# A change to a kernel

A Trainium2 kernel in raw Bass. Each change is traced through the code before it is run; then its result is given, and at the end why.

## The inputs

From the reference program:

~~~python
kernel_name = 'mk_audio_tower_d1_tok_audfeat512_r4_2a58a2'
~~~

The reference program's inputs, by name, type and shape:

~~~text
x: float32 [128, 750, 32]
L0_tok_W: float32 [512, 128]
L0_tok_b: float32 [128]
L0_attn_Wq: float32 [8, 128, 64]
L0_attn_Wk: float32 [8, 128, 64]
L0_attn_Wv: float32 [8, 128, 128]
L0_attn_Wlt: float32 [1024, 128]
L0_ffn_Wr: float32 [128, 8]
L0_ffn_br: float32 [8]
L0_ffn_W1: float32 [8, 128, 512]
L0_ffn_b1: float32 [8, 512]
L0_ffn_W2: float32 [8, 512, 128]
L0_ffn_b2: float32 [8, 128]
~~~

## The kernel

This version passes the check below. Parts that the changes do not touch are left out, as marked.

~~~python
from contextlib import ExitStack
import concourse.bass as bass
from concourse import mybir
ALU = mybir.AluOpType
ACT = mybir.ActivationFunctionType
F32 = mybir.dt.float32
F32R = mybir.dt.float32r
I32 = mybir.dt.int32
AX_X = mybir.AxisListType.X
P = 128
B, L, FEAT = 128, 750, 32
PATCH, STRIDE = 16, 8
S = (L - PATCH) // STRIDE + 1
D = 128
H, E = 8, 64
NE, FF = 8, 512
FC = FF // P
EPS = 1e-5
T = B * S
ROW = STRIDE * FEAT
NROW = S + 1
KC = ROW // P
GB = 4
NG = B // GB
GT = GB * S
HH = H // 2
UN = 2 * GB
LAG_T, LAG_M, LAG_V = 2, 3, 7
CT = 512
NCH = T // CT
RT = CT // P
NT = T // P
AC = H * D // P
ROWW = D + 4
ROOM = T + P
TILES = 2 * NT + NE
SPARE = TILES - 2 * NT
SORTED_ROWS = NE * ROOM + SPARE * P
Y_ROWS = 2 * T + (NE + SPARE) * P
RING = 8
LAG_H, LAG_R, LAG_Y = 1, 2, 3
SETUP = 8
FIN = 4
assert TILES % RING == 0 and T % CT == 0 and GT <= 512 and HH * S == GT and H * S * D == S * H * D
def at_least(eng, sem, value):
    if isinstance(value, int) and value <= 0:
        return
    eng.wait_ge(sem, value)
# ... lines 49 to 53 left out
def exists(g):
    return not isinstance(g, int) or 0 <= g < NG
def build(nc, x, tok_w, tok_b, wq, wk, wv, wlt, wr, br, w1, b1, w2, b2, out):
    ax_dram = nc.dram_tensor("ax_scratch", (T * H * D,), F32, kind="Internal").ap()
    h_dram = nc.dram_tensor("h_scratch", (D, T), F32, kind="Internal").ap()
    sorted_dram = nc.dram_tensor("sorted_scratch", (SORTED_ROWS, ROWW), F32, kind="Internal").ap()
# ... lines 60 to 63 left out
    with ExitStack() as ctx, nc.allow_non_contiguous_dma("biases once"):
        def sb(name, shape, dt=F32, stack=ctx):
            return stack.enter_context(nc.sbuf_tensor(name, shape, dt))
        def sem(name):
            return ctx.enter_context(nc.semaphore(name))
        ident = sb("ident", [P, P])
        center = sb("center", [P, P])
# ... lines 71 to 85 stand in the diff
        first = ExitStack()
        tokw = sb("tokw", [P, 2 * KC, D], stack=first)
        tokb = sb("tokb", [D, 1], stack=first)
# ... lines 89 to 92 left out
        b2_l = sb("b2_l", [1, NE * D], F32R, stack=first)
        xin = sb("xin", [NROW, 2, GB, ROW], stack=first)
# ... lines 95 to 102 stand in the diff
        xn = sb("xn", [S, 2, GB, D], stack=first)
        z = sb("z", [D, 2, GB, H, S], stack=first)
# ... lines 105 to 113 left out
        raw = sb("raw", [P, 4096], stack=first)
        first.close()
# ... lines 116 to 122 stand in the diff
        arow = sb("arow", [P, 2, RT, H * D], stack=second)
        hch = sb("hch", [D, 2, CT], stack=second)
        aT_h = sb("aT_h", [P, 2, CT], F32R, stack=second)
# ... lines 126 to 139 stand in the diff
        posf = sb("posf", [P, 2, RT], stack=second)
        posi = sb("posi", [P, 2, 2, RT], I32, stack=second)
        goal = sb("goal", [P, 2, RT], stack=second)
        trow = sb("trow", [P, 2, 2, RT, ROWW], stack=second)
# ... lines 144 to 152 left out
        whose = sb("whose", [1, TILES], stack=second)
# ... lines 154 to 163 left out
        ytok = sb("ytok", [P, 4, D], stack=third)
# ... lines 165 to 167 left out
        bank = [ctx.enter_context(nc.psum_tensor(f"bank{i}", [P, 512], F32)) for i in range(8)]
        front_ps, score_ps, probT_ps, mix_ps, val_ps = bank[0:2], bank[2:4], bank[4:6], bank[6], bank[7]
        turn_ps, proj_ps, tok_ps, res_ps, count_ps, hc_ps, var_ps = bank[0:2], bank[2], bank[3], bank[4], bank[5], bank[6], bank[7]
        xt_ps, hid_ps, back_ps, y_ps = bank[0], bank[1:3], bank[3:5], bank[5:7]
        ws_small, ws_tok, ws_qk, ws_v, ws_lt, ws_1, ws_2 = (sem(n) for n in (
            "ws_small", "ws_tok", "ws_qk", "ws_v", "ws_lt", "ws_1", "ws_2"))
        cs = sem("cs")
        qkT_done, qkT_kept, pair_done, pair_kept = (sem(n) for n in ("qkT_done", "qkT_kept", "pair_done", "pair_kept"))
# ... lines 176 to 183 stand in the diff
        score_done, peak_kept, cent_kept, exp_kept, total_kept, inv_kept = (sem(n) for n in (
            "score_done", "peak_kept", "cent_kept", "exp_kept", "total_kept", "inv_kept"))
        prob_kept, probT_done, probT_kept = sem("prob_kept"), sem("probT_done"), sem("probT_kept")
        mix_done, mix_kept, val_done, val_kept = (sem(n) for n in ("mix_done", "mix_kept", "val_done", "val_kept"))
        val_out = [sem("val_out0"), sem("val_out1")]
# ... lines 189 to 200 stand in the diff
        tile_in = [sem(f"tile_in{i}") for i in range(RING)]
        xt_done, xh_kept, xl_kept, goal_read = (sem(n) for n in ("xt_done", "xh_kept", "xl_kept", "goal_read"))
        hid_done, pre_kept, back_done, hidh_kept, hidl_kept, y_done, y_kept = (sem(n) for n in (
            "hid_done", "pre_kept", "back_done", "hidh_kept", "hidl_kept", "y_done", "y_kept"))
        y_out = [sem(f"y_out{i}") for i in range(4)]
# ... lines 206 to 209 left out
        mm = nc.tensor.matmul
# ... lines 211 to 244 left out
        def tiles(eng, step):
# ... lines 246 to 251 stand in the diff
            for sm, v in waits:
                at_least(nc.gpsimd, sm, v)
            nc.gpsimd.sem_inc(passed, 1)
# ... lines 255 to 304 left out
            def chunk(c, i, q, more):
                if not isinstance(c, int) or c + 2 < NCH:
                    load_a(c + 2, i + 1, q)
# ... lines 308 to 331 left out
        def _(pool):
            count = [0]
            def const(ins):
                count[0] += 1
                ins.then_inc(cs, 1)
                return count[0]
# ... lines 338 to 344 stand in the diff
            const(pool.affine_select(out=ident[:], in_=ident[:], compare_op=ALU.not_equal, fill=1.0, base=0,
# ... lines 346 to 360 left out
            def scale_prob(g, k):
                n = UN * g + k
                at_least(pool, inv_kept, n + 1)
                at_least(pool, exp_kept, n + 1)
# ... lines 365 to 381 stand in the diff
                    src = raw[:, sl]
# ... lines 383 to 394 stand in the diff
                        pool.wait_ge(split_12, state["w"])
# ... lines 396 to 416 left out
            LAID = laid[0]
            assert LAID == SETUP
            for k in range(SPARE):
# ... lines 420 to 431 stand in the diff
                        pool.indirect_dma_start(
                            out=sorted_dram, out_offset=bass.IndirectOffsetOnAxis(ap=posi[:, q, choice, r:r + 1], axis=0),
                            in_=trow[:, q, choice, r], in_offset=None).then_inc(scattered[q], 16)
            steps_second(pool, chunk)
            pool.wait_ge(table, 1)
            for half in (0, 1):
                pool.wait_ge(scattered[half], 16 * 2 * RT * ((NCH + 1 - half) // 2))
            for e in range(NE):
                row = pool.value_load(padi[0:1, e:e + 1], min_val=e * ROOM, max_val=e * ROOM + T)
                pool.dma_start(sorted_dram[bass.ds(row, P), :], blank[:, e]).then_inc(pads_in, 16)
# ... lines 442 to 456 left out
        def _(act):
# ... lines 458 to 464 stand in the diff
            act.wait_ge(cs, 9)
            act.wait_ge(split_b2, 2)
            act.dma_start(b2s[1:2, :].bitcast(F32), b2_l[:].bitcast(F32)).then_inc(b2_moved, 16)
# ... lines 468 to 471 left out
            def keep_h(g):
# ... lines 473 to 475 left out
                A(hT[:], front_ps[0][:, 0:GT], ACT.Identity, bias=tokb[:]).then_inc(h_kept, 1)
            def keep_sq(g):
# ... lines 478 to 487 stand in the diff
                at_least(act, xnl_kept, g)
                A(xn_h[:], xnT[:, q], ACT.Copy).then_inc(xnh_kept, 1)
            for c in range(KC):
# ... lines 491 to 497 stand in the diff
                if k == 0 and more:
                    for c in range(KC):
# ... lines 500 to 507 stand in the diff
                    half = h // HH
# ... lines 509 to 513 left out
                if exists(g):
                    n = UN * g + k
                    at_least(act, cent_kept, n + 1)
                    at_least(act, prob_kept, n - 1)
# ... lines 518 to 524 stand in the diff
                    n = UN * gt + kt
# ... lines 526 to 539 left out
            def keep_aTh(c, j):
# ... lines 541 to 543 left out
                A(aT_h[:, j % 2], turn_ps[j % 2][:], ACT.Copy).then_inc(aTh_kept, 1)
            def keep_sq2(c):
# ... lines 546 to 561 stand in the diff
                A(dst, res_ps[:].rearrange("p (r d) -> p r d", r=RT), ACT.Copy).then_inc(res_kept, 1)
            def keep_gapexp(c):
                at_least(act, gap_kept, c + 1)
                A(top[:, 3], top[:, 2], ACT.Exp).then_inc(gapexp_kept, 1)
            for j in range(AC):
                keep_aTh(0, j)
            def chunk(c, i, q, more):
                for j in range(AC):
                    if more:
                        keep_aTh(c + 1, j)
# ... lines 572 to 584 stand in the diff
                    at_least(act, xt_done, n + 1)
                    at_least(act, hid_done, n - 1)
                    A(x_h[:, q % 2], xt_ps[:, 0:P], ACT.Copy).then_inc(xh_kept, 1)
                m = n - LAG_R
                if is_tile(m):
# ... lines 590 to 604 stand in the diff
                sl = slice(c * CT, (c + 1) * CT) if isinstance(c, int) else bass.ds(c * CT, CT)
                act.dma_start(out[sl, :].rearrange("(r p) d -> p r d", p=P), osb[:, q]).then_inc(out_sent[q], 16)
# ... lines 607 to 610 left out
        def _(dve):
            V = nc.vector
            dve.wait_ge(ws_small, 4 * 16)
            V.tensor_copy(b2s[0:1, :], b2raw[:]).then_inc(split_b2, 1)
            dve.wait_ge(split_b2, 1)
# ... lines 616 to 621 stand in the diff
            dve.wait_ge(split_lt, 1)
# ... lines 623 to 626 left out
            for j in range(2):
                dve.wait_ge(pair_done, j + 1)
                src = bank[4 + j][:].rearrange("p (h d) -> p h d", h=4)
                V.tensor_copy(pair_h[:, 4 * j:4 * j + 4], src).then_inc(qkT_kept, 1)
                dve.wait_ge(qkT_kept, 5 + j)
# ... lines 632 to 644 stand in the diff
                V.tensor_copy(xn[:, q], front_ps[1][0:S, :].rearrange("t (b d) -> t b d", b=GB)).then_inc(xn_kept, 1)
            def keep_z(g, h, q):
                at_least(dve, z_done, H * g + h + 1)
# ... lines 648 to 658 stand in the diff
                    sc = score_ps[k % 2][0:S, 0:GT].rearrange("i (h j) -> i h j", h=HH)
# ... lines 660 to 663 left out
                    V.tensor_tensor(cent[:, k % 2], sc, peak[:, k % 2].unsqueeze(2).to_broadcast([S, HH, S]),
# ... lines 665 to 672 stand in the diff
                if exists(g):
                    at_least(dve, exp_kept, n + 1)
                    V.tensor_reduce(total[:, k % 2], expo[:, k % 2], AX_X, ALU.add).then_inc(total_kept, 1)
# ... lines 676 to 681 stand in the diff
                at_least(dve, aTh_kept, AC * c + j + 1)
# ... lines 683 to 685 left out
            def keep_h1(c, i, q):
# ... lines 687 to 689 left out
                else:
# ... lines 691 to 714 stand in the diff
                    link(c, V.tensor_tensor(key[:], eq[:], rank[:], ALU.mult))
                    link(c, V.tensor_reduce(kk, key[:], AX_X, ALU.max))
                    link(c, V.tensor_tensor(one[:], rank[:], wide(kk), ALU.is_equal))
                    if which == 0:
                        link(c, V.scalar_tensor_tensor(lg[:], one[:], -3.0e38, lg[:], ALU.mult, ALU.add))
                V.tensor_tensor(mask[:], one1[:], one2[:], ALU.add).then_inc(mask_kept, 1)
                V.tensor_tensor(top[:, 2], top[:, 1], top[:, 0], ALU.subtract).then_inc(gap_kept, 1)
# ... lines 722 to 744 left out
            def chunk(c, i, q, more):
                keep_h1(c, i, q)
# ... lines 747 to 756 stand in the diff
            steps_second(dve, chunk)
            done = [0]
            def then(ins):
                done[0] += 1
                ins.then_inc(route, 1)
                dve.wait_ge(route, NR * NCH + done[0])
# ... lines 763 to 772 left out
            for e in range(NE):
                then(V.tensor_scalar(past[:], tile_no[:], cum[:, e + 1:e + 2], None, ALU.is_ge))
# ... lines 775 to 785 stand in the diff
                    V.tensor_tensor(x_l[:, q % 2], xt_ps[:, 0:P], x_h[:, q % 2].bitcast(F32), ALU.subtract).then_inc(xl_kept, 1)
                m = n - LAG_H
                if is_tile(m):
# ... lines 789 to 795 stand in the diff
                    qm = (q - LAG_R) % RING
                    at_least(dve, hidh_kept, m + 1)
# ... lines 798 to 803 stand in the diff
                at_least(dve, out_sent[q], 16 * i)
                for choice, kept in ((0, sum1_kept), (1, sum2_kept)):
# ... lines 806 to 819 left out
        def _(pe):
# ... lines 821 to 855 left out
            def centre(g):
                at_least(pe, h_kept, g + 1)
# ... lines 858 to 864 stand in the diff
                    ins = nc.tensor.transpose(front_ps[1][0:S, b * D:(b + 1) * D], xnT[:, q, b * S:(b + 1) * S], ident[:])
                ins.then_inc(xn_done, 1)
            def make_z(g, h):
                if h == 0:
                    at_least(pe, xnh_kept, g + 1)
                    at_least(pe, xnl_kept, g + 1)
                if h == 1:
                    at_least(pe, xn_kept, g + 1)
                if h >= 2:
                    at_least(pe, z_kept, H * g + h - 1)
                three(front_ps[h % 2][:, 0:GT], pair_h[:, h], pair_l[:, h], xn_h[:], xn_l[:],
                      True, True).then_inc(z_done, 1)
            for c in range(KC):
                turn_x(0, c, 0, 0)
# ... lines 879 to 884 stand in the diff
            def step(g, k, i, q):
                more = exists(g + 1)
# ... lines 887 to 893 left out
                if more:
                    if k == 0:
                        turn_x(g + 1, 0, i + q, 1 - q)
                    if k == 1:
# ... lines 898 to 907 stand in the diff
                    at_least(pe, val_kept, H * gv + h)
                    mm(val_ps[:, 0:GT], wvs[:, h], mix[:, h], start=True, stop=True).then_inc(val_done, 1)
                if more:
                    if k == 0:
# ... lines 912 to 919 stand in the diff
                    at_least(pe, prob_kept, n + 1)
                    at_least(pe, probT_kept, n - 1)
                    for m in range(HH):
                        ins = nc.tensor.transpose(probT_ps[kt % 2][0:S, m * S:(m + 1) * S], prob[:, kt % 2, m], ident[0:S, 0:S])
                    ins.then_inc(probT_done, 1)
                gm, km = back(g, k, LAG_M)
                if exists(gm):
# ... lines 927 to 931 left out
                    mm(mix_ps[:, 0:GT], xn[:, qm, km % GB], probT[:, km % 2], start=True, stop=True).then_inc(mix_done, 1)
            steps_first(pe, step)
# ... lines 934 to 940 stand in the diff
                if j == 0:
                    if isinstance(c, int):
# ... lines 943 to 949 left out
            def project(c, j):
# ... lines 951 to 955 left out
                three(proj_ps[:], wlt_h[:, j], wlt_l[:, j], aT_h[:, j % 2], aT_l[:, j % 2],
# ... lines 957 to 980 stand in the diff
                for r in range(RT):
                    ins = nc.tensor.transpose(res_ps[:, r * D:(r + 1) * D], h1[:, q, r * P:(r + 1) * P], ident[:])
                ins.then_inc(res_done, 1)
            def count(c):
                at_least(pe, mask_kept, c + 1)
# ... lines 986 to 995 stand in the diff
# ... lines 996 to 998 left out
            def chunk(c, i, q, more):
                for j in range(AC + 1):
                    if j == 3:
                        variance2(c)
                    if more and j < AC:
# ... lines 1004 to 1010 stand in the diff
                    if more and j:
                        project(c + 1, j - 1)
                    if j == 5:
                        turn_tok(c)
                    if j == 6:
                        turn_res(c, q)
# ... lines 1017 to 1025 stand in the diff
                    nc.tensor.transpose(xt_ps[:, 0:P], tin[:, q, 0:D], ident[:]).then_inc(xt_done, 1)
# ... lines 1027 to 1033 stand in the diff
                    mm(hid_ps[b][:], x_h[:, b], high, start=True, stop=False)
                    mm(hid_ps[b][:], x_l[:, b], high, start=False, stop=False)
                    mm(hid_ps[b][:], x_h[:, b], low, start=False, stop=True).then_inc(hid_done, 1)
                m = n - LAG_R
                if is_tile(m):
# ... lines 1039 to 1041 left out
                    for f in range(FC):
                        ins = nc.tensor.transpose(back_ps[b][:, f * P:(f + 1) * P], pre[:, b, f * P:(f + 1) * P], ident[:])
                    ins.then_inc(back_done, 1)
# ... lines 1045 to 1062 stand in the diff
def kernel(**inputs):
# ... lines 1064 to 1077 left out
~~~

## The check

Each version is built for the chip and then run in the instruction-level simulator with its race detector on. The run must end, and the outputs must be finite and agree with the reference within bounds. A version can fail by a data race, a semaphore race, a deadlock, NaN or inf, wrong values, a read of memory that it has not written, or a refusal by the build. The simulator fills memory that was never written with NaN and refuses most reads of bytes that still belong to an earlier tile. The race detector takes semaphore waits and drains, with what follows from them, as order. Queue order serves between TensorE's matmuls and transposes, except in the row-tile case below; on another engine it does not order a compute instruction's write after an earlier compute instruction's read, whatever the distance. It also counts as data races, when nothing orders them, two engines on one PSUM bank and 32-partition quadrant, reads included; two matmuls from different row tiles of one tiling mode into one bank and quadrant; and two Pool instructions in which different Q7 cores both read or both write the same 16 partitions, the cores being counted from each operand's start partition. A wait on an engine's compute instruction covers its earlier compute instructions. Most reads of SBUF or PSUM bytes last written under another tensor's name are refused, padding included.

## Change 1, to the kernel above

~~~diff
--- before.py
+++ after.py
@@ -71,15 +71,16 @@
         average = sb("average", [P, P])
         ones = sb("ones", [P, P])
         before = sb("before", [P, P])
-        eps = sb("eps", [P, 1])
         wlt_h = sb("wlt_h", [P, AC, D], F32R)
         wlt_l = sb("wlt_l", [P, AC, D], F32R)
         w1_h = sb("w1_h", [D, NE * FF], F32R)
         w1_l = sb("w1_l", [D, NE * FF], F32R)
-        w2_h = sb("w2_h", [P, NE * FC * D], F32R)
-        w2_l = sb("w2_l", [P, NE * FC * D], F32R)
+        w2s = sb("w2s", [P, NE * FC, 2, D], F32R)
         wrs = sb("wrs", [D, NE])
-        brs = sb("brs", [1, NE])
+        brs = sb("brs", [P, NE])
+        before_r = sb("before_r", [P, P], F32R)
+        ones_r = sb("ones_r", [P, P], F32R)
+        power = sb("power", [P, GB])
         ones2 = sb("ones2", [2, P], F32R)
         b2s = sb("b2s", [2, NE * D], F32R)
         rank = sb("rank", [P, RT, NE])
@@ -95,8 +96,10 @@
         xT = sb("xT", [P, KC, GB, NROW], stack=first)
         hT = sb("hT", [D, GT], stack=first)
         sqA = sb("sqA", [D, GT], stack=first)
-        stdA = sb("stdA", [D, GT], stack=first)
-        rstdA = sb("rstdA", [D, GT], stack=first)
+        hcA = sb("hcA", [D, GT], stack=first)
+        varA = sb("varA", [S, GB], stack=first)
+        rstdA = sb("rstdA", [S, GB], stack=first)
+        diag = sb("diag", [S, GB, S], stack=first)
         xnT = sb("xnT", [D, 2, GT], stack=first)
         xn_h = sb("xn_h", [D, GT], F32R, stack=first)
         xn_l = sb("xn_l", [D, GT], F32R, stack=first)
@@ -116,7 +119,7 @@
         h1tok = sb("h1tok", [P, NT, D])
         wtab = sb("wtab", [P, 2, NT])
         padi = sb("padi", [1, NE], I32)
-        whosei = sb("whosei", [1, TILES], I32)
+        whosei = sb("whosei", [1, TILES + 12], I32)
         wherei = sb("wherei", [1, TILES], I32)
         goals = sb("goals", [P, RING], I32)
         second = ExitStack()
@@ -126,14 +129,15 @@
         aT_l = sb("aT_l", [P, 2, CT], F32R, stack=second)
         h1 = sb("h1", [D, 2, CT], stack=second)
         sqB = sb("sqB", [D, CT], stack=second)
-        stdB = sb("stdB", [D, CT], stack=second)
-        tT = sb("tT", [D, CT], stack=second)
+        hcB = sb("hcB", [D, CT], stack=second)
+        varB = sb("varB", [P, RT], stack=second)
+        rstdB = sb("rstdB", [P, 2, RT], stack=second)
         lg = sb("lg", [P, RT, NE], stack=second)
         eq = sb("eq", [P, RT, NE], stack=second)
         key = sb("key", [P, RT, NE], stack=second)
         one1 = sb("one1", [P, RT, NE], stack=second)
         one2 = sb("one2", [P, RT, NE], stack=second)
-        mask = sb("mask", [P, RT, NE], stack=second)
+        mask = sb("mask", [P, RT, NE], F32R, stack=second)
         place = sb("place", [P, RT, NE], stack=second)
         top = sb("top", [P, 8, RT], stack=second)
         base = sb("base", [P, NE], stack=second)
@@ -176,8 +180,8 @@
         split_lt, split_12, split_b2, b2_moved = (sem(n) for n in ("split_lt", "split_12", "split_b2", "b2_moved"))
         x_in = [sem("x_in0"), sem("x_in1")]
         xT_done, xT_kept, h_done, h_kept, h_out = (sem(n) for n in ("xT_done", "xT_kept", "h_done", "h_kept", "h_out"))
-        hc_done, sq_kept, var_done, std_kept, rstd_kept = (sem(n) for n in (
-            "hc_done", "sq_kept", "var_done", "std_kept", "rstd_kept"))
+        hc_done, sq_kept, hcs_kept, var_done, var_kept, rstd_kept, diag_kept, spread_done = (sem(n) for n in (
+            "hc_done", "sq_kept", "hcs_kept", "var_done", "var_kept", "rstd_kept", "diag_kept", "spread_done"))
         xnT_kept, xnh_kept, xnl_kept, xn_done, xn_kept = (sem(n) for n in (
             "xnT_kept", "xnh_kept", "xnl_kept", "xn_done", "xn_kept"))
         z_done, z_kept = sem("z_done"), sem("z_kept")
@@ -189,12 +193,12 @@
         a_in = [sem("a_in0"), sem("a_in1")]
         aT_done, aTh_kept, aTl_kept, proj_done, h1_kept = (sem(n) for n in (
             "aT_done", "aTh_kept", "aTl_kept", "proj_done", "h1_kept"))
-        hc2_done, sq2_kept, var2_done, std2_kept, rstd2_kept, t_kept = (sem(n) for n in (
-            "hc2_done", "sq2_kept", "var2_done", "std2_kept", "rstd2_kept", "t_kept"))
+        hc2_done, sq2_kept, hcs2_kept, var2_done, var2_kept, rstd2_kept = (sem(n) for n in (
+            "hc2_done", "sq2_kept", "hcs2_kept", "var2_done", "var2_kept", "rstd2_kept"))
         lg_done, route, mask_kept, gap_kept, gapexp_kept, count_done, posi_kept = (sem(n) for n in (
             "lg_done", "route", "mask_kept", "gap_kept", "gapexp_kept", "count_done", "posi_kept"))
-        tok_done, trow_kept, res_done, res_kept, goal_kept = (sem(n) for n in (
-            "tok_done", "trow_kept", "res_done", "res_kept", "goal_kept"))
+        tok_done, trow1_kept, trow2_kept, res_done, res_kept, goal_kept = (sem(n) for n in (
+            "tok_done", "trow1_kept", "trow2_kept", "res_done", "res_kept", "goal_kept"))
         scattered = [sem("scattered0"), sem("scattered1")]
         passed = sem("passed")
         table, pads_in, b1_in = sem("table"), sem("pads_in"), sem("b1_in")
@@ -246,6 +250,12 @@
             blocks(eng, TILES, RING, step)
             for n in range(TILES, TILES + LAG_Y + 1):
                 step(n, n // RING, n % RING)
+        def tile_experts(eng, i):
+            sl = slice(RING * i, RING * i + 12) if isinstance(i, int) else bass.ds(RING * i, 12)
+            regs = expert_regs[eng.engine]
+            eng.load(regs, whosei[0:1, sl])
+            return [eng.snap(r, min_val=0, max_val=NE - 1) for r in regs]
+        expert_regs = {eng.engine: [eng.alloc_register(f"expert{j}") for j in range(12)] for eng in (nc.tensor, nc.vector)}
         def is_tile(n):
             return not isinstance(n, int) or 0 <= n < TILES
         def pool_waits(*waits):
@@ -338,7 +348,7 @@
             const(pool.memset(ident[:], 0.0))
             const(pool.memset(average[:], 1.0 / D))
             const(pool.memset(center[:], -1.0 / D))
-            const(pool.memset(eps[:], EPS))
+            const(pool.memset(power[:], -0.5))
             const(pool.memset(ones[:], 1.0))
             const(pool.memset(before[:], 1.0))
             pool.wait_ge(cs, count[0])
@@ -365,17 +375,24 @@
                 at_least(pool, probT_done, n - 1)
                 nc.gpsimd.tensor_tensor(prob[:, k % 2], expo[:, k % 2],
                                         inv[:, k % 2].unsqueeze(2).to_broadcast([S, HH, S]), ALU.mult).then_inc(prob_kept, 1)
+            def root(g):
+                at_least(pool, var_kept, g + 1)
+                at_least(pool, diag_kept, g)
+                nc.gpsimd.tensor_tensor(rstdA[:], varA[:], power[0:S, :], ALU.pow).then_inc(rstd_kept, 1)
             def low_xn(g, q):
                 at_least(pool, xnh_kept, g + 1)
                 at_least(pool, z_done, H * g)
                 nc.gpsimd.tensor_tensor(xn_l[:], xnT[:, q], xn_h[:].bitcast(F32), ALU.subtract).then_inc(xnl_kept, 1)
+            root(0)
             low_xn(0, 0)
             state = {"w": 0}
             def step(g, k, i, q):
                 if k == 2 and exists(g + 1):
-                    low_xn(g + 1, 1 - q)
+                    root(g + 1)
                 if exists(g):
                     scale_prob(g, k)
+                if k == 3 and exists(g + 1):
+                    low_xn(g + 1, 1 - q)
                 if isinstance(g, int) and g in (0, 1) and k in (1, 3, 5, 7):
                     j = (k - 1) // 2
                     sl = slice(j * 1024, (j + 1) * 1024)
@@ -383,12 +400,12 @@
                     if g == 0:
                         if k == 1:
                             pool.wait_ge(ws_1, 16)
-                        hi, lo = w1_h, w1_l
+                        hi, lo = w1_h[:, sl], w1_l[:, sl]
                     else:
                         if k == 1:
                             pool.wait_ge(ws_2, 16)
-                        hi, lo = w2_h, w2_l
-                    hi, lo = hi[:, sl], lo[:, sl]
+                        hi, lo = w2s[:, 8 * j:8 * j + 8, 0], w2s[:, 8 * j:8 * j + 8, 1]
+                        src = src.rearrange("p (a d) -> p a d", d=D)
                     state["w"] += 2
                     split(src, hi, lo, state["w"] - 1)
                     if g == 0 and k == 7:
@@ -420,12 +437,16 @@
                 row = NE * ROOM + k * P
                 pool.dma_start(sorted_dram[row:row + P, :], blank[:, NE + k]).then_inc(pads_in, 16)
             def chunk(c, i, q, more):
+                at_least(pool, var2_kept, c + 1)
+                at_least(pool, trow1_kept, c - 1)
+                nc.gpsimd.tensor_tensor(rstdB[:, q], varB[:], power[:], ALU.pow).then_inc(rstd2_kept, 1)
                 pool_waits((scattered[q], 16 * 2 * RT * i if isinstance(c, int) else 8 * 2 * RT * (c - q)))
                 nc.gpsimd.tensor_copy(trow[:, q, :, :, D:D + 1].bitcast(I32), goal[:].unsqueeze(3)).then_inc(goal_kept, 1)
                 pool_waits((goal_kept, LAID + 2 * c + 1))
                 nc.gpsimd.tensor_scalar(goal[:], goal[:], float(CT), None, ALU.add).then_inc(goal_kept, 1)
                 pool_waits((goal_kept, LAID + 2 * c + 2),
-                           (trow_kept, 2 * (c + 1)),
+                           (trow1_kept, c + 1),
+                           (trow2_kept, c + 1),
                            (posi_kept, c + 1))
                 for choice in (0, 1):
                     for r in range(RT):
@@ -458,7 +479,7 @@
             A = nc.scalar.activation
             act.dma_start(tokb[:], tok_b.rearrange("(d o) -> d o", o=1)).then_inc(ws_small, 16)
             act.dma_start(wrs[:], wr).then_inc(ws_small, 16)
-            act.dma_start(brs[:], br.rearrange("(o e) -> o e", o=1)).then_inc(ws_small, 16)
+            act.dma_start(brs[:], br.partition_broadcast(P)).then_inc(ws_small, 16)
             act.dma_start(b2raw[:], b2.rearrange("(o e) d -> o (e d)", o=1)).then_inc(ws_small, 16)
             act.dma_start(raw[:, 2 * H * E:2 * H * E + AC * D], wlt.rearrange("(c p) d -> p c d", p=P)).then_inc(ws_lt, 16)
             act.wait_ge(ws_small, 4 * 16)
@@ -478,10 +499,9 @@
                 at_least(act, hc_done, g + 1)
                 at_least(act, var_done, g)
                 A(sqA[:], front_ps[1][:, 0:GT], ACT.Square).then_inc(sq_kept, 1)
-            def keep_std(g):
-                at_least(act, var_done, g + 1)
-                at_least(act, rstd_kept, g)
-                A(stdA[:], front_ps[0][:, 0:GT], ACT.Sqrt, bias=eps[:]).then_inc(std_kept, 1)
+            def keep_hc(g):
+                at_least(act, xnT_kept, g)
+                A(hcA[:], front_ps[1][:, 0:GT], ACT.Copy).then_inc(hcs_kept, 1)
             def keep_xnh(g, q):
                 at_least(act, xnT_kept, g + 1)
                 at_least(act, z_done, H * g)
@@ -491,7 +511,7 @@
                 keep_xT(0, c)
             keep_h(0)
             keep_sq(0)
-            keep_std(0)
+            keep_hc(0)
             keep_xnh(0, 0)
             def step(g, k, i, q):
                 more = exists(g + 1)
@@ -500,8 +520,6 @@
                         keep_xT(g + 1, c)
                 if k == 1 and more:
                     keep_h(g + 1)
-                if k == 2 and more:
-                    keep_std(g + 1)
                 gv, h = back(g, k, LAG_V)
                 if exists(gv):
                     a = H * gv + h
@@ -518,7 +536,8 @@
                     A(expo[:, k % 2], cent[:, k % 2], ACT.Exp, scale=1.0 / E).then_inc(exp_kept, 1)
                 if k == 1 and more:
                     keep_sq(g + 1)
-                if k == 2 and more:
+                    keep_hc(g + 1)
+                if k == 3 and more:
                     keep_xnh(g + 1, 1 - q)
                 gt, kt = back(g, k, LAG_T)
                 if exists(gt):
@@ -546,16 +565,11 @@
                 at_least(act, hc2_done, c + 1)
                 at_least(act, var2_done, c)
                 A(sqB[:], hc_ps[:], ACT.Square).then_inc(sq2_kept, 1)
-            def keep_std2(c):
-                at_least(act, var2_done, c + 1)
-                at_least(act, t_kept, c)
-                A(stdB[:], var_ps[:], ACT.Sqrt, bias=eps[:]).then_inc(std2_kept, 1)
+                at_least(act, tok_done, c)
+                A(hcB[:], hc_ps[:], ACT.Copy).then_inc(hcs2_kept, 1)
             def keep_trow(c, q):
-                at_least(act, tok_done, c + 1)
-                at_least(act, scattered[q], 16 * 2 * RT * (c // 2) if isinstance(c, int) else 8 * 2 * RT * (c - q))
-                act.wait_ge(goal_kept, SETUP)
-                for choice in (0, 1):
-                    A(trow[:, q, choice, :, 0:D], tok_ps[:].rearrange("p (r d) -> p r d", r=RT), ACT.Copy).then_inc(trow_kept, 1)
+                at_least(act, trow1_kept, c + 1)
+                A(trow[:, q, 1, :, 0:D], trow[:, q, 0, :, 0:D], ACT.Copy).then_inc(trow2_kept, 1)
             def keep_res(c):
                 at_least(act, res_done, c + 1)
                 dst = h1tok[:, c * RT:(c + 1) * RT] if isinstance(c, int) else h1tok[:, bass.ds(c * RT, RT)]
@@ -572,13 +586,11 @@
                     if j == 1:
                         keep_sq2(c)
                     if j == 3:
-                        keep_std2(c)
-                    if j == 5:
+                        keep_res(c)
+                    if j == 6:
+                        keep_gapexp(c)
+                    if j == 7:
                         keep_trow(c, q)
-                    if j == 6:
-                        keep_res(c)
-                    if j == 7:
-                        keep_gapexp(c)
             steps_second(act, chunk)
             def tile(n, i, q):
                 if is_tile(n):
@@ -590,15 +602,6 @@
                     at_least(act, back_done, m + 1)
                     at_least(act, y_done, m - 1)
                     A(hid_h[:, (q - LAG_R) % 2], back_ps[(q - LAG_R) % 2][:], ACT.Relu).then_inc(hidh_kept, 1)
-                m = n - LAG_Y
-                if is_tile(m):
-                    qm = (q - LAG_Y) % RING
-                    at_least(act, y_done, m + 1)
-                    if isinstance(m, int):
-                        at_least(act, y_out[qm % 4], 16 * (m // 4))
-                    else:
-                        act.wait_ge(y_out[qm % 4], 4 * (m - qm % 4))
-                    A(ytok[:, qm % 4], y_ps[qm % 2][:, 0:D], ACT.Copy).then_inc(y_kept, 1)
             tiles(act, tile)
             def send(c, i, q):
                 at_least(act, sum2_kept, c + 1)
@@ -616,6 +619,8 @@
             V.tensor_tensor(b2_l[:], b2raw[:], b2s[0:1, :].bitcast(F32), ALU.subtract).then_inc(split_b2, 1)
             dve.wait_ge(cs, 9)
             V.tensor_copy(ones2[:], ones[0:2, :]).then_inc(split_b2, 1)
+            V.tensor_copy(ones_r[:], ones[:]).then_inc(split_b2, 1)
+            V.tensor_copy(before_r[:], before[:]).then_inc(split_b2, 1)
             dve.wait_ge(ws_lt, 16)
             lt = raw[:, 2 * H * E:2 * H * E + AC * D].rearrange("p (c d) -> p c d", c=AC)
             V.tensor_copy(wlt_h[:], lt).then_inc(split_lt, 1)
@@ -632,13 +637,20 @@
                 ins = V.tensor_tensor(pair_l[:, 4 * j:4 * j + 4], src, pair_h[:, 4 * j:4 * j + 4].bitcast(F32),
                                       ALU.subtract)
             ins.then_inc(pair_kept, 1)
-            def keep_rstd(g, q):
-                at_least(dve, std_kept, g + 1)
-                at_least(dve, xnT_kept, g)
-                V.reciprocal(rstdA[:], stdA[:]).then_inc(rstd_kept, 1)
+            def keep_var(g):
+                at_least(dve, var_done, g + 1)
+                at_least(dve, rstd_kept, g)
+                V.tensor_scalar(varA[:], front_ps[0][0:S, 0:GB], EPS, None, ALU.add).then_inc(var_kept, 1)
+            def keep_diag(g):
                 at_least(dve, rstd_kept, g + 1)
+                at_least(dve, spread_done, g)
+                V.tensor_tensor(diag[:], ident[0:S, 0:S].unsqueeze(1).to_broadcast([S, GB, S]),
+                                rstdA[:].unsqueeze(2).to_broadcast([S, GB, S]), ALU.mult).then_inc(diag_kept, 1)
+            def keep_xnT(g, q):
+                at_least(dve, spread_done, g + 1)
+                at_least(dve, hcs_kept, g + 1)
                 at_least(dve, score_done, UN * (g - 1))
-                V.tensor_tensor(xnT[:, q], front_ps[1][:, 0:GT], rstdA[:], ALU.mult).then_inc(xnT_kept, 1)
+                V.tensor_tensor(xnT[:, q], front_ps[0][:, 0:GT], hcA[:], ALU.mult).then_inc(xnT_kept, 1)
             def keep_xn(g, q):
                 at_least(dve, xn_done, g + 1)
                 at_least(dve, mix_done, UN * (g - 1))
@@ -648,11 +660,13 @@
                 at_least(dve, score_done, UN * (g - 1))
                 V.tensor_copy(z[:, q, :, h, :],
                               front_ps[h % 2][:, 0:GT].rearrange("d (b j) -> d b j", b=GB)).then_inc(z_kept, 1)
-            keep_rstd(0, 0)
+            keep_var(0)
+            keep_diag(0)
+            keep_xnT(0, 0)
             keep_xn(0, 0)
             for h in range(H):
                 keep_z(0, h, 0)
-            Z_AT = {3: (0,), 4: (1, 2), 5: (3, 4), 6: (5, 6), 7: (7,)}
+            Z_AT = {4: (0,), 5: (1, 2), 6: (3, 4, 5), 7: (6, 7)}
             def step(g, k, i, q):
                 if exists(g):
                     n = UN * g + k
@@ -665,8 +679,8 @@
                                     ALU.subtract).then_inc(cent_kept, 1)
                 if exists(g + 1):
                     if k == 2:
-                        keep_rstd(g + 1, 1 - q)
-                    if k == 3:
+                        keep_var(g + 1)
+                    if k == 4:
                         keep_xn(g + 1, 1 - q)
                     for h in Z_AT.get(k, ()):
                         keep_z(g + 1, h, 1 - q)
@@ -676,6 +690,11 @@
                     at_least(dve, total_kept, n + 1)
                     at_least(dve, prob_kept, n - 1)
                     V.reciprocal(inv[:, k % 2], total[:, k % 2]).then_inc(inv_kept, 1)
+                if exists(g + 1):
+                    if k == 2:
+                        keep_diag(g + 1)
+                    if k == 3:
+                        keep_xnT(g + 1, 1 - q)
             steps_first(dve, step)
             first_part_over(dve)
             def keep_aTl(c, j):
@@ -691,24 +710,32 @@
                     dve.wait_ge(a_in[q], 16 * (c - q + 2))
                 at_least(dve, res_done, c - 1)
                 V.tensor_tensor(h1[:, q], proj_ps[:], hch[:, q], ALU.add).then_inc(h1_kept, 1)
-            def keep_t(c):
-                at_least(dve, std2_kept, c + 1)
-                V.reciprocal(stdB[:], stdB[:]).then_inc(rstd2_kept, 1)
+            def keep_var2(c):
+                at_least(dve, var2_done, c + 1)
+                at_least(dve, rstd2_kept, c)
+                V.tensor_scalar(varB[:], var_ps[:, 0:RT], EPS, None, ALU.add).then_inc(var2_kept, 1)
+            def keep_trow(c, q):
+                at_least(dve, tok_done, c + 1)
                 at_least(dve, rstd2_kept, c + 1)
-                at_least(dve, tok_done, c)
-                V.tensor_tensor(tT[:], hc_ps[:], stdB[:], ALU.mult).then_inc(t_kept, 1)
-            NR = 22
+                at_least(dve, scattered[q], 16 * 2 * RT * (c // 2) if isinstance(c, int) else 8 * 2 * RT * (c - q))
+                dve.wait_ge(goal_kept, SETUP)
+                V.tensor_tensor(trow[:, q, 0, :, 0:D], tok_ps[:].rearrange("p (r d) -> p r d", r=RT),
+                                rstdB[:, q].unsqueeze(2).to_broadcast([P, RT, D]), ALU.mult).then_inc(trow1_kept, 1)
+            NR = 23
             step_no = [0]
             wide = lambda a: a.unsqueeze(2).to_broadcast([P, RT, NE])
             def link(c, ins):
                 step_no[0] += 1
                 ins.then_inc(route, 1)
                 dve.wait_ge(route, NR * c + step_no[0])
-            def choose(c):
+            def choose(c, q):
                 step_no[0] = 0
                 at_least(dve, lg_done, c + 1)
                 at_least(dve, count_done, c)
-                link(c, V.tensor_copy(lg[:], count_ps[:, 0:RT * NE].rearrange("p (r e) -> p r e", r=RT)))
+                at_least(dve, rstd2_kept, c + 1)
+                link(c, V.tensor_tensor(lg[:], count_ps[:, 0:RT * NE].rearrange("p (r e) -> p r e", r=RT),
+                                        wide(rstdB[:, q]), ALU.mult))
+                link(c, V.tensor_tensor(lg[:], lg[:], brs[:].unsqueeze(1).to_broadcast([P, RT, NE]), ALU.add))
                 for which, one, m, kk in ((0, one1, top[:, 0], top[:, 4]), (1, one2, top[:, 1], top[:, 5])):
                     link(c, V.tensor_reduce(m, lg[:], AX_X, ALU.max))
                     link(c, V.tensor_tensor(eq[:], lg[:], wide(m), ALU.is_equal))
@@ -747,10 +774,12 @@
                 for j in range(AC):
                     if more:
                         keep_aTl(c + 1, j)
+                    if j == 3:
+                        keep_var2(c)
                     if j == 4:
-                        keep_t(c)
-                    if j == 5:
-                        choose(c)
+                        choose(c, q)
+                    if j == 6:
+                        keep_trow(c, q)
                     if j == 7:
                         weigh(c)
                 rows_of(c, q)
@@ -775,11 +804,15 @@
                 then(V.scalar_tensor_tensor(where[:], past[:], jump[:, e:e + 1], where[:], ALU.mult, ALU.add))
                 then(V.tensor_tensor(whose[:], whose[:], past[:], ALU.add))
             then(V.tensor_scalar(whose[:], whose[:], float(NE - 1), None, ALU.min))
-            then(V.tensor_copy(whosei[:], whose[:]))
+            then(V.memset(whosei[:], 0))
+            then(V.tensor_copy(whosei[:, 4:4 + TILES], whose[:]))
             V.tensor_copy(wherei[:], where[:]).then_inc(table, 1)
             dve.wait_ge(table, 1)
             dve.wait_ge(b1_in, 16)
+            experts = {}
             def tile(n, i, q):
+                if q == 0:
+                    experts["now"] = tile_experts(dve, i)
                 if is_tile(n):
                     at_least(dve, xh_kept, n + 1)
                     at_least(dve, hid_done, n - 1)
@@ -789,7 +822,7 @@
                     qm = (q - LAG_H) % RING
                     at_least(dve, hid_done, m + 1)
                     at_least(dve, back_done, m - 1)
-                    e = dve.value_load(whosei[0:1, bass.ds(m, 1)], min_val=0, max_val=NE - 1)
+                    e = experts["now"][4 + q - LAG_H]
                     V.tensor_tensor(pre[:, qm % 2], hid_ps[qm % 2][:], b1b[:, bass.ds(e * FF, FF)], ALU.add).then_inc(pre_kept, 1)
                 m = n - LAG_R
                 if is_tile(m):
@@ -798,6 +831,16 @@
                     at_least(dve, y_done, m - 1)
                     V.scalar_tensor_tensor(hid_l[:, qm % 2], back_ps[qm % 2][:], 0.0, hid_h[:, qm % 2].bitcast(F32),
                                            ALU.max, ALU.subtract).then_inc(hidl_kept, 1)
+                m = n - LAG_Y
+                if is_tile(m):
+                    qm = (q - LAG_Y) % RING
+                    at_least(dve, y_done, m + 1)
+                    if isinstance(m, int):
+                        at_least(dve, y_out[qm % 4], 16 * (m // 4))
+                    else:
+                        dve.wait_ge(y_out[qm % 4], 4 * (m - qm % 4))
+                    V.tensor_reduce(ytok[:, qm % 4], y_ps[qm % 2][:, 0:2 * D].rearrange("p (h d) -> p d h", h=2),
+                                    AX_X, ALU.add).then_inc(y_kept, 1)
             tiles(dve, tile)
             def total_of(c, i, q):
                 at_least(dve, y_in[q], 32 * (i + 1))
@@ -858,7 +901,12 @@
                 mm(front_ps[1][:, 0:GT], center[:], hT[:], start=True, stop=True).then_inc(hc_done, 1)
             def variance(g):
                 at_least(pe, sq_kept, g + 1)
-                mm(front_ps[0][:, 0:GT], average[:], sqA[:], start=True, stop=True).then_inc(var_done, 1)
+                for b in range(GB):
+                    ins = mm(front_ps[0][0:S, b:b + 1], sqA[:, b * S:(b + 1) * S], average[:, 0:1], start=True, stop=True)
+                ins.then_inc(var_done, 1)
+            def spread(g):
+                at_least(pe, diag_kept, g + 1)
+                mm(front_ps[0][:, 0:GT], ones[0:S, :], diag[:], start=True, stop=True).then_inc(spread_done, 1)
             def turn_xn(g, q):
                 at_least(pe, xnT_kept, g + 1)
                 for b in range(GB):
@@ -879,6 +927,7 @@
             embed(0)
             centre(0)
             variance(0)
+            spread(0)
             turn_xn(0, 0)
             for h in range(H):
                 make_z(0, h)
@@ -898,10 +947,10 @@
                         embed(g + 1)
                     if k == 2:
                         variance(g + 1)
-                    if k == 3:
+                    if k == 4:
                         turn_xn(g + 1, 1 - q)
-                    if k >= 4:
-                        make_z(g + 1, 2 * (k - 4) + 1)
+                    for h in {5: (1,), 6: (3,), 7: (6,)}.get(k, ()):
+                        make_z(g + 1, h)
                 gv, h = back(g, k, LAG_V)
                 if exists(gv):
                     at_least(pe, mix_kept, UN * gv + (h // HH + 1) * GB)
@@ -912,8 +961,10 @@
                         turn_x(g + 1, 1, i + q, 1 - q)
                     if k == 1:
                         centre(g + 1)
-                    if 3 <= k < 7:
-                        make_z(g + 1, 2 * (k - 3))
+                    if k == 3:
+                        spread(g + 1)
+                    for h in {4: (0,), 5: (2,), 6: (4, 5), 7: (7,)}.get(k, ()):
+                        make_z(g + 1, h)
                 gt, kt = back(g, k, LAG_T)
                 if exists(gt):
                     n = UN * gt + kt
@@ -934,7 +985,7 @@
             first_part_over(pe)
             pe.wait_ge(split_lt, 2)
             pe.wait_ge(split_12, 16)
-            pe.wait_ge(split_b2, 3)
+            pe.wait_ge(split_b2, 5)
             pe.wait_ge(b2_moved, 16)
             def turn_a(c, j, q):
                 m = AC * c + j
@@ -957,24 +1008,24 @@
                       j == 0, j == AC - 1).then_inc(proj_done, 1)
             def centre2(c, q):
                 at_least(pe, h1_kept, c + 1)
-                at_least(pe, t_kept, c)
+                at_least(pe, hcs2_kept, c)
                 mm(hc_ps[:], center[:], h1[:, q], start=True, stop=True).then_inc(hc2_done, 1)
             def variance2(c):
                 at_least(pe, sq2_kept, c + 1)
-                at_least(pe, std2_kept, c)
-                mm(var_ps[:], average[:], sqB[:], start=True, stop=True).then_inc(var2_done, 1)
+                at_least(pe, var2_kept, c)
+                for r in range(RT):
+                    ins = mm(var_ps[:, r:r + 1], sqB[:, r * P:(r + 1) * P], average[:, 0:1], start=True, stop=True)
+                ins.then_inc(var2_done, 1)
             def logits(c):
-                at_least(pe, t_kept, c + 1)
+                at_least(pe, hcs2_kept, c + 1)
                 at_least(pe, posi_kept, c)
                 for r in range(RT):
-                    o = count_ps[:, r * NE:(r + 1) * NE]
-                    mm(o, tT[:, r * P:(r + 1) * P], wrs[:], start=True, stop=False)
-                    ins = mm(o, ones[0:1, :], brs[:], start=False, stop=True)
+                    ins = mm(count_ps[:, r * NE:(r + 1) * NE], hcB[:, r * P:(r + 1) * P], wrs[:], start=True, stop=True)
                 ins.then_inc(lg_done, 1)
             def turn_tok(c):
-                at_least(pe, trow_kept, 2 * c)
+                at_least(pe, trow1_kept, c)
                 for r in range(RT):
-                    ins = nc.tensor.transpose(tok_ps[:, r * D:(r + 1) * D], tT[:, r * P:(r + 1) * P], ident[:])
+                    ins = nc.tensor.transpose(tok_ps[:, r * D:(r + 1) * D], hcB[:, r * P:(r + 1) * P], ident[:])
                 ins.then_inc(tok_done, 1)
             def turn_res(c, q):
                 at_least(pe, res_kept, c)
@@ -986,10 +1037,10 @@
                 m2 = mask[:].rearrange("p r e -> p (r e)")
                 for back_by in range(RT):
                     n = (RT - back_by) * NE
-                    mm(count_ps[:, 64 + back_by * NE:64 + RT * NE], before[:] if back_by == 0 else ones[:], m2[:, 0:n],
+                    mm(count_ps[:, 64 + back_by * NE:64 + RT * NE], before_r[:] if back_by == 0 else ones_r[:], m2[:, 0:n],
                        start=back_by == 0, stop=back_by == RT - 1)
                 for r in range(RT):
-                    ins = mm(count_ps[:, 128:128 + NE], ones[:], mask[:, r], start=r == 0, stop=r == RT - 1)
+                    ins = mm(count_ps[:, 128:128 + NE], ones_r[:], mask[:, r], start=r == 0, stop=r == RT - 1)
                 ins.then_inc(count_done, 1)
             for j in range(AC):
                 turn_a(0, j, 0)
@@ -1004,7 +1055,7 @@
                         turn_a(c + 1, j, 1 - q)
                     if j == 1:
                         centre2(c, q)
-                    if j == 5:
+                    if j == 4:
                         logits(c)
                     if j == AC:
                         count(c)
@@ -1017,9 +1068,12 @@
             steps_second(pe, chunk)
             pe.wait_ge(table, 1)
             pe.wait_ge(posi_kept, NCH)
-            pe.wait_ge(trow_kept, 2 * NCH)
+            pe.wait_ge(trow1_kept, NCH)
             pe.wait_ge(res_kept, NCH)
+            experts = {}
             def tile(n, i, q):
+                if q == 0:
+                    experts["now"] = tile_experts(pe, i)
                 if is_tile(n):
                     at_least(pe, tile_in[q], 16 * (i + 1))
                     at_least(pe, xl_kept, n)
@@ -1027,7 +1081,7 @@
                 m = n - LAG_H
                 if is_tile(m):
                     b = (q - LAG_H) % 2
-                    e = pe.value_load(whosei[0:1, bass.ds(m, 1)], min_val=0, max_val=NE - 1)
+                    e = experts["now"][4 + q - LAG_H]
                     at_least(pe, xl_kept, m + 1)
                     at_least(pe, pre_kept, m - 1)
                     high, low = w1_h[:, bass.ds(e * FF, FF)], w1_l[:, bass.ds(e * FF, FF)]
@@ -1045,18 +1099,18 @@
                 m = n - LAG_Y
                 if is_tile(m):
                     b = (q - LAG_Y) % 2
-                    e = pe.value_load(whosei[0:1, bass.ds(m, 1)], min_val=0, max_val=NE - 1)
+                    e = experts["now"][4 + q - LAG_Y]
                     at_least(pe, hidl_kept, m + 1)
                     at_least(pe, y_kept, m - 1)
-                    o = y_ps[b][:, 0:D]
-                    mm(o, ones2[:], b2s[:, bass.ds(e * D, D)], start=True, stop=False)
+                    weights = w2s[:].rearrange("p a h d -> p (a h d)")
                     for f in range(FC):
-                        high, low = (w[:, bass.ds(e * FF + f * D, D)] for w in (w2_h, w2_l))
+                        at = e * (FC * 2 * D) + f * 2 * D
                         hh, hl = hid_h[:, b, f * P:(f + 1) * P], hid_l[:, b, f * P:(f + 1) * P]
-                        mm(o, hh, high, start=False, stop=False)
-                        mm(o, hl, high, start=False, stop=False)
-                        ins = mm(o, hh, low, start=False, stop=f == FC - 1)
-                    ins.then_inc(y_done, 1)
+                        mm(y_ps[b][:, 0:2 * D], hh, weights[:, bass.ds(at, 2 * D)], start=f == 0, stop=False,
+                           skip_group_check=True)
+                        mm(y_ps[b][:, 0:D], hl, weights[:, bass.ds(at, D)], start=False, stop=False, skip_group_check=True)
+                    mm(y_ps[b][:, 0:D], ones2[:], b2s[:, bass.ds(e * D, D)], start=False, stop=True,
+                       skip_group_check=True).then_inc(y_done, 1)
             tiles(pe, tile)
 _INS = ['x', 'L0_tok_W', 'L0_tok_b', 'L0_attn_Wq', 'L0_attn_Wk', 'L0_attn_Wv', 'L0_attn_Wlt', 'L0_ffn_Wr',
         'L0_ffn_br', 'L0_ffn_W1', 'L0_ffn_b1', 'L0_ffn_W2', 'L0_ffn_b2']
~~~

### Trace

1. The diff, in order.
   - Constants: `eps` goes. `w2_h`/`w2_l` merge into `w2s`. `brs` becomes [P, NE]. `before_r`, `ones_r` and `power` arrive.
   - First part: `stdA` goes, `rstdA` shrinks to [S, GB], and `hcA`, `varA` and `diag` arrive. `whosei` gains 12 entries.
   - Second part: `stdB`/`tT` become `hcB`, `varB`, `rstdB`. `mask` becomes F32R.
   - Semaphores: `std_kept`, `std2_kept`, `t_kept` and `trow_kept` go. `hcs_kept`, `var_kept`, `diag_kept`, `spread_done`, `hcs2_kept`, `var2_kept`, `trow1_kept` and `trow2_kept` come.
   - `tile_experts` loads 12 registers per ring.
   - Pool: `root(g)`, the later `low_xn`, the `w2s` split, and the root in `chunk`.
   - ACT: `keep_hc` replaces `keep_std`, `keep_xnh` moves to k == 3, and in `chunk` `keep_res` goes to j == 3, `keep_gapexp` to 6, `keep_trow` to 7. The `ytok` copy leaves.
   - DVE: `keep_var`, `keep_diag`, `keep_xnT`, a new `Z_AT`, `keep_var2`, `choose(c, q)`, `keep_trow`, `NR = 23`, and a `ytok` reduce.
   - PE: column-wise variance, `spread`, new `make_z` slots, `logits` at j == 4, F32R counts, and the `hh` y matmuls 256 columns wide.

2. Shapes. S = 734 // 8 + 1 = 92, GT = 368, T = 11776, NCH = 23, RT = 4, AC = 8 * 128 / 128 = 8. `w2s` holds 8 * 4 * 2 * 128 * 4 = 32768 bytes per partition, equal to the two buffers it replaces. The two F32R squares add 512 bytes each. The total cannot be formed from the printed lines.

3. Does `front_ps[0]` stay ordered in the first part? `variance` writes columns 0 to 3 after `sq_kept`; ACT issues `keep_sq` after `keep_h`, whose read of the same bank PE already awaited through `h_kept` in `centre`. DVE reads in `keep_var` after `var_done`. `spread` waits for `diag_kept`, which follows `rstd_kept`, which follows `var_kept`. `keep_xnT` reads after `spread_done`. `make_z` with h == 0 rewrites the bank after `xnh_kept`, which follows `xnT_kept`. Ordered.

4. `front_ps[1]`: ACT reads it in `keep_sq` and `keep_hc`. `turn_xn` waits for `xnT_kept`, and `keep_xnT` waits for `hcs_kept, g + 1`. That closes the bank. The buffers `hcA`, `varA`, `rstdA` and `diag` are protected by `xnT_kept, g`, `rstd_kept, g`, `diag_kept, g` and `spread_done, g` in turn.

5. Can the first part lock up? Take g = 0. At k = 2 PE runs `variance(1)`, DVE `keep_var(1)`, and Pool `root(1)` before `scale_prob(0, 2)`. DVE then makes `inv` for k = 2, which needs `exp_kept` and an older `prob_kept`, then `keep_diag(1)`. At k = 3 PE runs `spread(1)` in its second slot; DVE ends its step with `keep_xnT(1)`, ACT then does `keep_xnh` and Pool `low_xn`. At k = 4 PE runs `turn_xn` and z 0. For the tightest z, PE issues 3, 4 and 5 at k = 6; z 5 needs z 3 kept, which DVE does in step 6 as soon as z 3 is done. No cycle shows in the printed lines.

6. Arithmetic. `spread` with `ones[0:S, :]` puts rstd of each token on all partitions. `choose` scales the product by `rstdB` and then adds `brs`, which equals the old logits. Its links number one more than before, matching NR from 22 to 23.

7. Second part, reuse of `hcB`: ACT waits for `tok_done, c` before rewriting it, and `logits(c-1)` precedes `turn_tok(c-1)` on PE. Closed by that wait.

8. The moved blocks in ACT's `chunk` need a trip by hand, c = 0 and more true. ACT's queue, in program order:
   - j = 0: `keep_aTh(1, 0)`.
   - j = 1: `keep_aTh(1, 1)`, then `keep_sq2(0)`.
   - j = 2: `keep_aTh(1, 2)`.
   - j = 3: `keep_aTh(1, 3)`, then `keep_res(0)`, which opens with `at_least(act, res_done, c + 1)`, so `res_done` >= 1.
   - j = 4: `keep_aTh(1, 4)`, only after that wait.

9. Who raises `res_done` to 1? Only `turn_res(0, q)`, under `if j == 6:` in PE's `chunk`, a line the diff leaves in place. Is `res_done` already at 1 from a prologue? The printed prologue after `first_part_over(pe)` shows waits and `turn_a(0, j, 0)`; no printed line there increments it, and the per-chunk count c + 1 leaves no surplus.

10. Can PE reach j = 6 without ACT's `keep_aTh(1, 4)`? At j = 5 PE runs `if more and j: project(c + 1, j - 1)`, that is `project(1, 4)`, before its j = 6 block. It multiplies `aT_h[:, 0]` and `aT_l[:, 0]`, the slots of j = 4. The waits of `project`, lines 951 to 955, are left out. The data still fixes the order: `aT_h[:, j % 2]` for j = 4 is written by `keep_aTh(1, 4)`, and `aT_l` for j = 4 by DVE's `keep_aTl(1, 4)`, whose printed wait is `aTh_kept, AC * c + j + 1` = 8 + 4 + 1 = 13.

11. So the ring is: ACT at `keep_res(0)` waits for PE's `turn_res(0)`. PE sits at `project(1, 4)`, waiting for the operands of j = 4. DVE, which makes the low one, waits for `aTh_kept` >= 13. ACT's increment to 13 stands behind `keep_res(0)` in ACT's own queue. The Trainium skill calls the ScalarE queue strict FIFO, so the later copy cannot overtake. If `project` did not wait for these operands, it would race in the kernel that passes, so the wait must be there in some form.

12. Could the old placing have had the same ring? There `keep_res` stood at j = 6 of ACT, after `keep_aTh(1, 6)`. PE at j = 6 needed `project(1, 5)`, already supplied, and then issued `turn_res`. The old order is therefore consistent, and the move from 6 to 3 is what closes the ring.

13. The other moved ACT items: `keep_gapexp` at j = 6 needs `gap_kept` from `choose` at DVE's j = 4, which needs `logits` at PE's j = 4. `keep_trow` at j = 7 needs DVE's `keep_trow` at j = 6, after `turn_tok` at PE's j = 5. Both would be consistent by themselves.

14. Tail. `whosei[:, 4:4 + TILES]` is filled after a memset, and the index `4 + q - LAG_Y` is at least 1, within 12. In y, `start=f == 0` clears the bank once and the later matmuls add to columns already written. The DVE reduce adds the two halves after `y_done`. No refusal can be read from what is printed.

15. Weighing. The ring of steps 8 to 11 is met on every schedule at the first chunk that has a successor, after a first part that traces clean. The F32R `mask`, the Pool `pow` and the space sum are only possible build complaints. The forecast is a hang in chunk 0 of the second part: ACT on `res_done`, PE before `project(1, 4)`, DVE on `aTh_kept`.

Verdict before the run: it deadlocks (chance of passing: 4 in 100).

### Result

The version deadlocked.

~~~text
DeadlockException: Deadlock detected!
simulate(): machine quiescent with 6 timeline(s) still parked — deadlock:
  Core 0: PE waits for ACT, ACT waits for PE.
  The program has branches, so an instruction said to be still to come may never run.
  Core 0: PE is stuck at I-6785 (EventSemaphore, just before kernel.py:216): aTh_kept (Sem156) is 12 and must be >= 13. ACT I-2403 (Activation, kernel.py:563) would add 1, but comes 2 instructions after I-2400, where ACT is stuck; 43 more instructions would add to it.
  Core 0: ACT is stuck at I-2400 (Activation, kernel.py:576): res_done (Sem176) is 0 and must be >= 1. PE I-6806 (Matmult, kernel.py:1033) would add 1, but comes 19 instructions after I-6785, where PE is stuck; 6 more instructions would add to it.
  Core 0: SP is stuck at I-187 (EventSemaphore, just before kernel.py:311): aT_done (Sem155) is 14 and must be >= 16. PE I-6797 (Matmult, kernel.py:999) would add 1, but comes 11 instructions after I-6785, where PE is stuck; 41 more instructions would add to it.
  Core 0: PL is stuck at I-1027 (EventSemaphore, just before kernel.py:453): trow1_kept (Sem174) is 0 and must be >= 1. DVE I-3727 (TensorTensor, kernel.py:722) would add 1, but comes 23 instructions after I-3686, where DVE is stuck; 6 more instructions would add to it.
  Core 0: DVE is stuck at I-3686 (EventSemaphore, just before kernel.py:703): aTh_kept (Sem156) is 12 and must be >= 13. ACT I-2403 (Activation, kernel.py:563) would add 1, but comes 2 instructions after I-2400, where ACT is stuck; 43 more instructions would add to it.
~~~

## Trying a fix

Steps 8 to 12 found this ring: ACT waits at `keep_res(0)` with `res_done` 0 of 1, and PE and DVE want `aTh_kept` 13 while it is 12. The repair must put `keep_res` behind `keep_aTh(c + 1, 4)` and `(c + 1, 5)`; j == 6 does.

~~~diff
--- before.py
+++ after.py
@@ -586,7 +586,6 @@
                     if j == 1:
                         keep_sq2(c)
-                    if j == 3:
+                    if j == 6:
                         keep_res(c)
-                    if j == 6:
                         keep_gapexp(c)
                     if j == 7:
~~~

ACT now supplies the high operands for j = 4, 5 and 6 before it waits for `turn_res(c, q)`, which on PE needs only `project(c + 1, 5)` ahead of it. `keep_gapexp` then finds `gap_kept` from DVE's j == 4, and still precedes `weigh` at j == 7. No count or space changes. The remaining risk includes the tail, which the deadlock hid: the register loads, the wider y product and the reduce. Chance of passing: 85 in 100.

The patched version passed the check.

The pass confirms that the ring is gone, and that the tail passes the check. The patched version was not run on a chip. It cures the fault and gives up the early `keep_res`. Two claims go too far. The cause's "must put `keep_res` behind" holds only while `turn_res` stays at `j == 6`: raising `res_done` in an earlier PE step, such as `j == 3`, would break the ring by the printed lines. The forecast's "needs only `project(c + 1, 5)` ahead of it" omits `turn_a(c + 1, 6)`.

## Why change 1 failed

The deciding rule comes from the code and the message: two in-order queues each hold, behind a wait, the increment that the other awaits. Before the change, ACT's `keep_res(c)` stood at `j == 6`, after the copies that PE needs to reach `turn_res(c, q)`.

A chip would likely hang too: the waits are in the program, and the Trainium skill's PSUM page calls the ScalarE queue strict FIFO. That was not run.

The trace in hindsight. Steps 8 to 11 decided it, and step 12 gave the safe place. Steps 10 and 11 inferred `project`'s wait from left-out lines; the message bears it out with PE parked on the same count, though it does not name `project`. The clean first part of steps 3 to 5 agrees with the run reaching the second part. The build complaints left possible in step 15 did not arise, and the patched version passed with the tail of step 14 unchanged. No second fault showed.

To carry over. When a consumer's block is moved earlier in one engine's queue, check where in its own queue the producing engine raises the awaited semaphore, and whether it needs before that point, directly or through another engine, an increment now queued behind the moved wait.
